# Transformer layer with two attentions, state-write updates, MLP and LoRA output

A Trainium2 kernel in raw Bass, and a series of changes to it. Each change is traced through the code, then its result is given.

The kernel runs B * S = 1024 tokens as NT = 8 tiles of 128 rows, with one hand-written instruction stream per engine and semaphores as the only ordering between them. The first loop loads a tile of `x` and a tile of weights, takes the weights' signs on the scalar engine, sums their absolute values on the vector engine and normalises `x`. A sign-weight attention over A_KV = 8 key-value heads follows, splitting queries into `hi_st` and `lo_st`, which DMAs stack into `q_op`. `residual` then adds the attention output to `x` and normalises it tile by tile, with the gpsimd engine computing the reciprocal standard deviations, before a second, rotary attention. The last loop runs two state writes, an MLP and a low-rank output projection for each tile.

## The inputs

The reference program's inputs, by name, type and shape:

~~~text
x: float32 [2, 512, 1024]
pos_BxS: int32 [2, 512]
ctx_1024: float32 [2, 1024, 256]
L0_attn_q_weight: float32 [1024, 1024]
L0_attn_q_scale: float32 [1024]
L0_attn_k_weight: float32 [256, 1024]
L0_attn_k_scale: float32 [256]
L0_attn_v_weight: float32 [256, 1024]
L0_attn_v_scale: float32 [256]
L0_attn_o_weight: float32 [1024, 1024]
L0_attn_o_scale: float32 [1024]
L0_xattn_attn_read_w: float32 [256, 3, 4]
L0_xattn_attn_read_g: float32 [768]
L0_xattn_attn_read_b: float32 [768]
L0_xattn_qkv_w: float32 [3, 256, 256]
L0_xattn_attn_wod_w: float32 [264, 256]
L0_xattn_attn_wab_w: float32 [112, 256]
L0_xattn_attn_wab_b: float32 [112]
L0_xattn_attn_du_w: float32 [256, 8]
L0_xattn_attn_du_b: float32 [256]
L0_xattn_mlp_read_w: float32 [256, 2, 4]
L0_xattn_mlp_read_g: float32 [512]
L0_xattn_mlp_read_b: float32 [512]
L0_xattn_mlp_wod_w: float32 [264, 1024]
L0_xattn_mlp_wab_w: float32 [112, 1024]
L0_xattn_mlp_wab_b: float32 [112]
L0_xattn_mlp_du_w: float32 [256, 8]
L0_xattn_mlp_du_b: float32 [256]
L0_ffn_gate: float32 [8, 16]
L0_ffn_kernel: float32 [1024, 1024]
L0_ffn_bias: float32 [1024]
L0_ffn_lora_A: float32 [16, 32, 1024]
L0_ffn_lora_B: float32 [16, 1024, 32]
L0_ffn_lora_A_shared: float32 [32, 1024]
L0_ffn_lora_B_shared: float32 [1024, 32]
~~~

## The kernel

This version passes the check below. Parts that the changes do not touch are left out, as marked.

~~~python
from contextlib import ExitStack
import numpy as np
import concourse.bass as bass
from concourse import mybir
F32 = mybir.dt.float32
F32R = mybir.dt.float32r
F16 = mybir.dt.float16
BF16 = mybir.dt.bfloat16
I32 = mybir.dt.int32
ALU = mybir.AluOpType
ACT = mybir.ActivationFunctionType
AX_X = mybir.AxisListType.X
ds = bass.ds
P = 128
B, S, D = 2, 512, 1024
T = B * S
NT = T // P
KC = D // P
QT = S // P
LN_EPS = 1e-5
A_HD, A_KV = 32, 8
A_REP = D // A_HD // A_KV
KVD = A_KV * A_HD
QKV = D + 2 * KVD
A_SCALE = float(1.0 / np.sqrt(A_HD))
A_MAX = 3 * A_HD
A_ROWS = A_MAX + 2
V_GAIN = 64.0
H, C, RH = 256, 4, 16
HS, DR, M = H // RH, 8, 1024
X_NH = 16
X_HD = H // X_NH
HALF = X_HD // 2
HC = P // C
NQ = 4
X_QUADS = X_NH // NQ
X_MAX = 4 * X_HD
X_SCALE = float(1.0 / np.sqrt(X_HD))
N_A = (C - 1) * RH
N_AB = 2 * N_A + RH
N_Z = H + N_A
N_W = H + N_AB + DR
SSM_EPS = 1e-5
N_LORA, RANK = 16, 32
# ... lines 45 to 47 left out
MAGIC = 1.5 * 2.0 ** 23
TWO_PI = 2 * np.pi
# ... lines 50 to 52 left out
ROPE_INV = (np.float32(1) / np.power(np.float32(10000), np.arange(HALF, dtype=np.float32) / np.float32(HALF))).astype(np.float32)
COLS = {}
# ... lines 55 to 58 left out
N_COLS = _at
ROWS = {}
# ... lines 61 to 64 left out
N_ROWS = _at
N_SCALES = KVD + D
def build_program(nc, d, out, stop=9):
    ctx = ExitStack()
    with ctx:
        def sb(name, shape, dt=F32):
            return ctx.enter_context(nc.sbuf_tensor(name, shape, dt))
        def sem(name):
            return ctx.enter_context(nc.semaphore(name))
        def scratch(name, shape):
            return nc.dram_tensor(name, shape, F32).ap()
        psum = ctx.enter_context(nc.psum_tensor("psum", [P, 8, 512], F32))
# ... lines 77 to 120 left out
        trig_n, trig_r = (region_p[:, _o + n * 2 * NT * HALF:_o + (n + 1) * 2 * NT * HALF].rearrange("p (k t f) -> p k t f", k=2, f=HALF)
                          for n in range(2))
        q_op = [sb(f"q_op{u}", [P, A_REP, S], F32R) for u in range(2)]
        kr = sb("kr", [P, 2 * NQ * S], F32R)
        k_op = [kr[:, u * S:(u + 1) * S] for u in range(2)]
# ... lines 126 to 129 left out
        kx_op = [kr[:, u * NQ * S:(u + 1) * NQ * S].rearrange("p (j n) -> p j n", j=NQ) for u in range(2)]
        st = sb("st", [P, 2, 2, 6])
        mv = sb("mv", [P, 2, 2])
        ve = sb("ve", [P, 2, 1])
        rstd = sb("rstd", [P, 2, 1])
# ... lines 135 to 158 left out
        rope_a = yn[:, 2 * H:3 * H]
        mvs = sb("mvs", [P, 2 * NT])
        ves = sb("ves", [P, 1])
        rstds = sb("rstds", [P, NT])
        st3 = sb("st3", [P, 3, 2, 6])
# ... lines 164 to 166 left out
        _w = [region_p[:, n * D:(n + 1) * D] for n in range(4)] + [region_w[:, 3 * S + n * D:3 * S + (n + 1) * D] for n in range(4)]
        h_in, h_mid, h_out, tanh_b, mlpT_f, out_t, abar, bbar = _w
        mlpT = mlpT_f.rearrange("p (f n) -> p f n", f=KC)
        h_a = region_w[:, 0:3 * H]
        z_b, e_b = region_w[:, 3 * H:3 * H + N_Z], region_w[:, 3 * H + N_Z:3 * H + 2 * N_Z]
        b_skip = abar[:, 3 * H:4 * H]
        sp_b = sb("sp_b", [P, N_Z])
        ab_b, r_b, rc_b = bbar[:, 3 * H:3 * H + 64], bbar[:, 3 * H + 64:3 * H + 64 + N_A], bbar[:, 3 * H + 128:3 * H + 128 + N_A]
        yT = v_g[:].rearrange("p b t e -> p (b t e)").rearrange("p (k n) -> p k n", k=2)
        low = sb("low", [DR, P])
        ax = bbar[:, 3 * H + 192:3 * H + 192 + R2]
        axT = region_w[0:R2, 3 * H + 2 * N_Z:3 * H + 2 * N_Z + P]
        lora_in = region_a[:, :].rearrange("p (s n) -> p s n", s=2 * R4)
        gate_b = region_w[:, 0:R4 * NT * RANK].rearrange("p (k n) -> p k n", k=R4)
        gate_a = region_w[:, R4 * NT * RANK:R4 * NT * RANK + NT * R8]
        a_eff = region_p[:, 0:KC * NT * RANK].rearrange("p (b c r) -> p b c r", b=NT, c=KC)
        b_eff = region_p[:, 2 * D:4 * D].rearrange("p (m n) -> p m n", m=2)
        a_scr = scratch("a_scr", [NT, P, KC * RANK])
        b_scr = scratch("b_scr", [NT * RANK, D])
        k_scr = scratch("k_scr", [2, B, KVD, S])
        qk_scr = scratch("qk_scr", [2, 2, H, T])
        y_scr = scratch("y_scr", [H, T])
        s_const = sem("const_loaded")
        block = ctx.enter_context(nc.Block())
        x_slot = [sem(f"x_slot{u}_loaded") for u in range(2)]
        w_qkv_loaded, w_o_loaded = sem("w_qkv_loaded"), sem("w_o_loaded")
        sign_q_done, sign_o_done = sem("sign_q_done"), sem("sign_o_done")
        abs_taken, abs_done = sem("abs_taken"), sem("abs_done")
        made = sem("constants_made")
        ln_step, ln_rstd = sem("ln_step"), sem("ln_rstd")
        xn_ready = sem("xn_ready")
        xT_done, xT_hi, xT_free = sem("xT_done"), sem("xT_hi"), sem("xT_free")
        means_done, c_ready = sem("weight_means_done"), sem("scales_ready")
        k_mm, k_hi_ready, k_lo_ready , k_stored = sem("k_mm"), sem("k_hi_ready"), sem("k_lo_ready"), sem("k_stored")
        v_mm, v_ready = sem("v_mm"), sem("v_ready")
        ang_step, trig_done = sem("ang_step"), sem("trig_done")
        q_mm, q_hi_ready, q_lo_ready = sem("q_mm"), sem("q_hi_ready"), sem("q_lo_ready")
        q_stacked = [sem(f"q_stacked{u}") for u in range(2)]
        k_loaded = [sem(f"k_loaded{u}") for u in range(2)]
        m_loaded = [sem(f"m_loaded{u}") for u in range(2)]
# ... lines 207 to 213 left out
        x_again = [sem(f"x_again{u}") for u in range(2)]
        op_mm, y0_ready, x1_ready = sem("op_mm"), sem("y0_ready"), sem("x1_ready")
        l_step, l_rstd, h_ready = sem("l_step"), sem("l_rstd"), sem("h_ready")
        hT_mm, hT_ready, y_mm = sem("hT_mm"), sem("hT_ready"), sem("y_mm")
        y_step, y_rstd, yn_ready = sem("y_step"), sem("y_rstd"), sem("yn_ready")
        ynT_mm, ynT_ready, qkv_mm = sem("ynT_mm"), sem("ynT_ready"), sem("qkv_mm")
        rope_step, vx_ready, rT_mm, r_hi, r_lo, qk_stored = (sem(n) for n in (
# ... lines 221 to 229 left out
        W = {n: sem(n) for n in (
            "w_mm", "low_ready", "du_mm", "z_ready", "az_ready", "e_ready", "l_ready", "sp_ready", "r_step",
            "da_ready", "abar_ready", "ha_ready", "b_step", "hn_ready")}
        h2T_mm, h2T_ready, y2_mm = sem("h2T_mm"), sem("h2T_ready"), sem("y2_mm")
        y2_step, y2_rstd, y2n_ready = sem("y2_step"), sem("y2_rstd"), sem("y2n_ready")
        y2T_mm, y2T_ready, gu_mm, tanh_ready, g_ready, mlp_ready = (sem(n) for n in (
            "y2T_mm", "y2T_ready", "gu_mm", "tanh_ready", "g_ready", "mlp_ready"))
        x2_ready, f_step, f_rstd, xf_ready = (sem(n) for n in ("x2_ready", "f_step", "f_rstd", "xf_ready"))
        fT_mm, fT_ready, ax_mm, ax_ready, axT_mm, axT_ready, f_mm, o_step, out_ready, out_stored = (sem(n) for n in (
            "fT_mm", "fT_ready", "ax_mm", "ax_ready", "axT_mm", "axT_ready", "f_mm", "o_step", "out_ready", "out_stored"))
        xatt_free = sem("a_finished")
        XI = X_QUADS * B
        NI = A_KV * B
        @block.sync
        def _(sp):
            sp.dma_start(cols[:], d["cols"]).then_inc(s_const, 16)
            sp.dma_start(rows[:], d["rows"]).then_inc(s_const, 16)
            sp.dma_start(scale_rows, d["scale_rows"]).then_inc(s_const, 16)
            sp.dma_start(pos_i[:], d["pos"]).then_inc(s_const, 16)
            sp.sem_inc(xT_done, 2)
            sp.sem_inc(sign_q_done, 1)
            sp.sem_inc(sign_o_done, 1)
            with sp.Fori(0, NT // 2) as it:
                for u in range(2):
                    i = it * 2 + u
                    sp.wait_ge(xT_done, i + 1)
                    sp.dma_start(x_in[:, u, :], d["x"][ds(i * P, P), :]).then_inc(x_slot[u], 16)
                    sp.wait_ge(sign_q_done, i + 1)
                    sp.wait_ge(abs_done, 2 * i + 1)
                    sp.dma_start(w_in_qkv, d["wT"][ds(i * P, P), 0:QKV]).then_inc(w_qkv_loaded, 16)
                    sp.wait_ge(sign_o_done, i + 1)
                    sp.wait_ge(abs_done, 2 * i + 2)
                    sp.dma_start(w_in_o, d["wT"][ds(i * P, P), QKV:QKV + D]).then_inc(w_o_loaded, 16)
            for n in range(4):
                b, m = n // 2, n % 2
                sp.wait_ge(k_hi_ready, n + 1)
                sp.wait_ge(k_lo_ready, n + 1)
                for part in range(2):
                    sp.dma_start(k_scr[part, b, m * P:(m + 1) * P, :], (hi_st, lo_st)[part][:].bitcast(F32)).then_inc(k_stored, 16)
            sp.wait_ge(k_stored, 2 * 16 * 4)
            sp.wait_ge(made, 16)
            sp.wait_ge(abs_done, 2 * NT + 2)
            sp.wait_ge(xT_done, NT + 2)
            for r in range(R4):
                sp.dma_start(lora_in[:, r, :], d["lora_a"][r]).then_inc(lora_loaded, 16)
                sp.dma_start(lora_in[:, R4 + r, :], d["lora_b"][r]).then_inc(lora_loaded, 16)
            sp.dma_start(gate_a, d["gate_a"]).then_inc(lora_loaded, 16)
            sp.dma_start(gate_b, d["gate_b"]).then_inc(lora_loaded, 16)
# ... lines 278 to 285 left out
            def stack_q(g, b):
# ... lines 287 to 293 left out
                for part in range(3):
                    src = (hi_st, hi_st, lo_st)[part]
                    for j in range(A_REP):
                        sp.dma_start(q_op[b][part * A_HD:(part + 1) * A_HD, j, :].bitcast(F32),
                                     src[j * A_HD:(j + 1) * A_HD, :].bitcast(F32)).then_inc(q_stacked[b], 16)
            def stack_m(g, b):
                i = g * 2 + b
                sp.wait_ge(m_hi_ready, i + 1)
                sp.wait_ge(m_lo_ready, i + 1)
                for r, src in ((A_MAX, m_hi), (A_MAX + 1, m_lo)):
                    sp.dma_start(q_op[b][r:r + 1].rearrange("o j n -> o (j n)").bitcast(F32), src[:].bitcast(F32)).then_inc(m_loaded[b], 16)
# ... lines 305 to 319 left out
            def load_x(i, u):
                sp.dma_start(x_in[:, u, :], d["x"][ds(i * P, P), :] if not isinstance(i, int) else d["x"][i * P:(i + 1) * P, :]).then_inc(x_again[u], 16)
# ... lines 322 to 329 left out
            with sp.Fori(0, NT // 2 - 1) as it:
                for u in range(2):
                    i = it * 2 + u
                    sp.wait_ge(x1_ready, i + 1)
                    load_x(i + 2, u)
                    store_qk(i)
# ... lines 336 to 356 left out
            def store_y(qd, b):
                i = qd * 2 + b
                sp.wait_ge(xatt_ready, i + 1)
                for j in range(NQ):
                    sp.dma_start(y_scr[ds(qd * NQ * X_HD + j * X_HD, X_HD), b * S:(b + 1) * S], att[j * 32:j * 32 + X_HD, :]).then_inc(y_stored, 16)
# ... lines 362 to 398 left out
        def _(pool):
# ... lines 400 to 421 left out
            with pool.Fori(0, NT // 2) as it:
                for u in range(2):
                    i = it * 2 + u
                    pool.wait_ge(ln_step, 4 * i + 4)
                    pool.tensor_tensor(rstd[:, u, :], ve[:, u, :], minus_half[:, 0:1], ALU.pow).then_inc(ln_rstd, 1)
            if stop < 2:
                return
            def values(g, b):
                i = g * 2 + b
                pool.wait_ge(pv_done, 4 * i + 4)
                pool.tensor_copy(v_g[:, b], v_all[:, b * QT:(b + 1) * QT, ds(g * A_HD, A_HD)]).then_inc(vg_ready, 1)
# ... lines 433 to 442 left out
            pool.wait_ge(v_ready, NT + 2)
            values(0, 0)
            values(0, 1)
            with pool.Fori(0, A_KV - 1) as g:
                normalise(g, 0)
                values(g + 1, 0)
                normalise(g, 1)
                values(g + 1, 1)
            normalise(A_KV - 1, 0)
            normalise(A_KV - 1, 1)
            if stop < 3:
                return
            pool.wait_ge(att_lo_ready, NI + 1)
            pool.wait_ge(pv_done, 8 + QT * NI)
            pool.sem_inc(xatt_free, 1)
            pool.memset(v_x, 0.0).then_inc(vx_zero, 1)
            with pool.Fori(0, NT) as i:
                pool.wait_ge(l_step, 4 * i + 4)
                pool.tensor_tensor(rstds[:, ds(i, 1)], ves[:], minus_half[:, 0:1], ALU.pow).then_inc(l_rstd, 1)
                pool.wait_ge(y_step, 10 * i + 10)
                pool.tensor_tensor(rs3[:], ve3[:], minus_half[:, 0:3], ALU.pow).then_inc(y_rstd, 1)
            if stop < 4:
                return
            pool.wait_ge(y_rstd, NT)
            pool.memset(kr[X_MAX:P, :].bitcast(F32), 0.0).then_inc(k_ones, 1)
            pool.wait_ge(k_ones, 1)
            pool.memset(kr[X_MAX:X_MAX + 2, :].bitcast(F32), 1.0).then_inc(k_ones, 1)
            def x_values(qd, b):
                i = qd * 2 + b
                pool.wait_ge(xpv_done, 4 * i + 4)
                pool.tensor_copy(v_q[:, b], v_x[:, b * QT:(b + 1) * QT, ds(qd * NQ * 32, NQ * 32)]).then_inc(xv_ready, 1)
            def x_normalise(qd, b):
                i = qd * 2 + b
                pool.wait_ge(xden_rec, i + 1)
                pool.wait_ge(y_stored, 16 * NQ * i + 16)
                pool.tensor_tensor(att, o_sb, den_sb, ALU.mult).then_inc(xatt_ready, 1)
# ... lines 479 to 493 left out
            def write(k, i, h):
                n = 2 * i + k
                h3 = h.rearrange("p (s r c) -> p s r c", s=HS, r=RH)
                a3 = abar[:, 0:3 * H].rearrange("p (s r c) -> p s r c", s=HS, r=RH)
                pool.wait_ge(W["sp_ready"], n + 1)
                pool.tensor_tensor(a3, sp_b[:, 0:H].rearrange("p (s r) -> p s r", s=HS).unsqueeze(3).broadcast_to([P, HS, RH, C - 1]),
                                   sp_b[:, H:].rearrange("p (r c) -> p r c", r=RH).unsqueeze(1).broadcast_to([P, HS, RH, C - 1]),
                                   ALU.mult).then_inc(W["da_ready"], 1)
                pool.wait_ge(W["abar_ready"], n + 1)
                pool.tensor_tensor(h_a.rearrange("p (s r c) -> p s r c", s=HS, r=RH), h3[:, :, :, 0:C - 1], a3,
                                   ALU.mult).then_inc(W["ha_ready"], 1)
            with pool.Fori(0, NT) as i:
                write(0, i, h_in)
                pool.wait_ge(y2_step, 5 * i + 5)
                pool.tensor_tensor(rs3[:, 0:2], ve3[:, 0:2], minus_half[:, 0:2], ALU.pow).then_inc(y2_rstd, 1)
                write(1, i, h_mid)
                pool.wait_ge(f_step, 4 * i + 4)
                pool.tensor_tensor(rstd[:, 0, :], ves[:], minus_half[:, 0:1], ALU.pow).then_inc(f_rstd, 1)
        @block.scalar
        def _(act):
            with act.Fori(0, NT // 2) as it:
                for u in range(2):
                    i = it * 2 + u
                    act.wait_ge(w_qkv_loaded, 16 * (i + 1))
                    act.activation(sign_qkv[:, ds(i, 1), :], w_in_qkv.unsqueeze(1), ACT.Sign).then_inc(sign_q_done, 1)
                    act.wait_ge(w_o_loaded, 16 * (i + 1))
                    act.activation(sign_o[:, ds(i, 1), :], w_in_o.unsqueeze(1), ACT.Sign).then_inc(sign_o_done, 1)
                    act.wait_ge(xT_done, i + 3)
                    for h in range(2):
# ... lines 523 to 532 left out
            for k in range(2):
                act.activation(trig[:, k], trig_r[:, k], ACT.Sin).then_inc(trig_done, 1)
            act.wait_ge(trig_done, 2)
            act.activation(trig[:, 2], trig[:, 0], ACT.Copy, scale=-1.0).then_inc(trig_done, 1)
            if stop < 2:
                return
            act.wait_ge(k_stored, 128)
            for r in range(R4):
                act.wait_ge(lora_mm, r + 1)
                act.activation(a_eff[:, :, :, r * R8:(r + 1) * R8],
                               psum[:, r, :].rearrange("p (c b r) -> p b c r", c=KC, b=NT), ACT.Copy).then_inc(lora_ready, 1)
            act.wait_ge(lora_stored, 16 * (NT + 2))
            act.sem_inc(pv_done, 8)
            def q_hi(g, b, first=False):
                i = g * 2 + b
                act.wait_ge(q_mm, i + 1)
                if not first:
                    act.wait_ge(q_stacked[1 - b], 16 * 3 * A_REP * (g + b))
                act.activation(hi_st[:], psum[:, 0, :], ACT.Identity, scale=c_q[:, ds(g, 1)]).then_inc(q_hi_ready, 1)
            def max_hi(g, b, first=False):
                i = g * 2 + b
                act.wait_ge(mT_done, i + 1)
                if not first:
                    act.wait_ge(m_loaded[1 - b], 32 * (g + b))
                act.activation(m_hi[:], psum[0:16, 1, 0:P], ACT.Copy).then_inc(m_hi_ready, 1)
            def exps(g, b, kts):
                i = g * 2 + b
                for kt in kts:
                    act.wait_ge(pv_done, 4 * i + kt + 7)
                    for j in range(A_REP):
                        n = 4 * kt + j
                        act.wait_ge(st_mm, 16 * i + n + 33)
                        act.activation(prob[:, kt % 2, j, :], psum[:, 4 + n % 2, :], ACT.Exp, scale=A_SCALE).then_inc(p_ready, 1)
            def copy_out(g, b, first=False):
                i = g * 2 + b
# ... lines 568 to 572 left out
            def att_hi(g, b):
                i = g * 2 + b
                act.wait_ge(att_ready, i + 1)
                act.activation(attT_hi[:, ds(g, 1), b * S:(b + 1) * S], att.unsqueeze(1), ACT.Copy).then_inc(att_hi_ready, 1)
# ... lines 577 to 650 left out
            def write(k, i):
                n = 2 * i + k
                act.wait_ge(W["w_mm"], n + 3)
                act.activation(low[:], psum[0:DR, 1, 0:P], ACT.Copy).then_inc(W["low_ready"], 1)
                act.wait_ge(W["az_ready"], n + 1)
                act.activation(e_b, e_b, ACT.Exp, scale=-1.0).then_inc(W["e_ready"], 1)
                act.wait_ge(W["e_ready"], n + 1)
                act.activation(e_b, e_b, ACT.Ln, bias=1.0).then_inc(W["l_ready"], 1)
                act.wait_ge(W["da_ready"], n + 1)
                act.activation(abar[:, 0:3 * H], abar[:, 0:3 * H], ACT.Exp, scale=-1.0).then_inc(W["abar_ready"], 1)
            g0, b0 = COLS["g2"][0], COLS["b2"][0]
            with act.Fori(0, NT) as i:
# ... lines 663 to 676 left out
                act.wait_ge(ax_mm, i + 1)
                act.activation(ax, psum[:, 5, 0:R2], ACT.Copy).then_inc(ax_ready, 1)
                act.wait_ge(axT_mm, i + 1)
                act.activation(axT, psum[0:R2, 5, 256:256 + P], ACT.Copy).then_inc(axT_ready, 1)
        @block.vector
        def _(dve):
            dve.memset(w_abs, 0.0).then_inc(abs_done, 2)
            dve.wait_ge(s_const, 64)
            dve.tensor_copy(pos_f[:], pos_i[:]).then_inc(ang_step, 1)
            dve.wait_ge(ang_step, 1)
# ... lines 687 to 690 left out
            def link(ins):
                nonlocal n_step
                ins.then_inc(ang_step, 1)
                n_step += 1
                dve.wait_ge(ang_step, n_step)
            for k in range(2):
                n, r = trig_n[:, k], trig_r[:, k]
                link(dve.tensor_scalar(n, ang, float(1 / TWO_PI), 0.25 * k, ALU.mult, ALU.add))
                link(dve.tensor_scalar(n, n, MAGIC, None, ALU.add))
                link(dve.tensor_scalar(n, n, -MAGIC, None, ALU.add))
                link(dve.scalar_tensor_tensor(r, n, -TP1, ang, ALU.mult, ALU.add))
                link(dve.scalar_tensor_tensor(r, n, -TP2, r, ALU.mult, ALU.add))
                link(dve.scalar_tensor_tensor(r, n, -TP3, r, ALU.mult, ALU.add))
                link(dve.tensor_scalar(r, r, float(k * np.pi / 2), 3.1415925, ALU.add, ALU.min))
                link(dve.tensor_scalar(r, r, -3.1415925, None, ALU.max))
            dve.sem_inc(trig_done, 1)
            with dve.Fori(0, NT // 2) as it:
                for u in range(2):
                    i = it * 2 + u
                    dve.wait_ge(x_slot[u], 16 * (it + 1))
                    for h in range(2):
                        dve.bn_stats(st[:, u, h, :], x_in[:, u, h * 512:(h + 1) * 512]).then_inc(ln_step, 1)
                    dve.wait_ge(ln_step, 4 * i + 2)
                    dve.bn_aggr(mv[:, u, :], st[:, u]).then_inc(ln_step, 1)
                    dve.wait_ge(ln_step, 4 * i + 3)
                    dve.tensor_scalar(ve[:, u, :], mv[:, u, 1:2], LN_EPS, None, ALU.add).then_inc(ln_step, 1)
                    dve.wait_ge(ln_rstd, i + 1)
                    dve.tensor_scalar(x_in[:, u, :], x_in[:, u, :], mv[:, u, 0:1], rstd[:, u, 0:1],
                                      ALU.subtract, ALU.mult).then_inc(xn_ready, 1)
                    dve.wait_ge(sign_q_done, i + 2)
                    dve.tensor_scalar(w_in_qkv.bitcast(I32), w_in_qkv.bitcast(I32), 0x7FFFFFFF, None, ALU.bitwise_and).then_inc(abs_taken, 1)
                    dve.wait_ge(sign_o_done, i + 2)
                    dve.tensor_scalar(w_in_o.bitcast(I32), w_in_o.bitcast(I32), 0x7FFFFFFF, None, ALU.bitwise_and).then_inc(abs_taken, 1)
                    dve.wait_ge(abs_done, 2 * i + 2)
                    dve.wait_ge(abs_taken, 2 * i + 2)
                    dve.tensor_tensor(w_abs[:, 0:QKV], w_in_qkv, w_abs[:, 0:QKV], ALU.add).then_inc(abs_done, 1)
                    dve.tensor_tensor(w_abs[:, QKV:], w_in_o, w_abs[:, QKV:], ALU.add).then_inc(abs_done, 1)
                    for h in range(2):
                        dve.wait_ge(xT_hi, 2 * i + h + 1)
                        dve.tensor_tensor(xnT_lo[:, 4 * h:4 * h + 4, ds(i * P, P)],
# ... lines 731 to 757 left out
            def q_lo(g, b):
                i = g * 2 + b
                dve.wait_ge(q_hi_ready, i + 1)
                dve.scalar_tensor_tensor(lo_st[:], psum[:, 0, :], c_q[:, ds(g, 1)], hi_st[:].bitcast(F32), ALU.mult, ALU.subtract).then_inc(q_lo_ready, 1)
            def maxima(g, b):
                i = g * 2 + b
                for n in range(16):
                    dve.wait_ge(s_mm, 16 * i + n + 1)
                    dve.tensor_reduce(m_neg[:, b, n:n + 1], psum[:, 2 + n % 2, :], AX_X, ALU.max, negate=True).then_inc(s_max, 1)
            def max_lo(g, b):
                i = g * 2 + b
                dve.wait_ge(m_hi_ready, i + 1)
                dve.tensor_tensor(m_lo[:], psum[0:16, 1, 0:P], m_hi[:].bitcast(F32), ALU.subtract).then_inc(m_lo_ready, 1)
            def invert(g, b):
                i = g * 2 + b
                dve.wait_ge(o_copied, 2 * i + 2)
                dve.reciprocal(den_sb, den_sb).then_inc(den_rec, 1)
# ... lines 775 to 791 left out
                step(g, 1, g + 1, 0, g + 1)
            step(A_KV - 1, 0, A_KV - 1, 1, None)
            step(A_KV - 1, 1, None, None, None)
            invert(A_KV - 1, 1)
            if stop < 3:
                return
            dve.wait_ge(trig_done, 4)
            def residual(i, u, use, h_done):
                for h in range(2):
                    dve.wait_ge(op_mm, 2 * i + h + 1)
                    if h == 0 and h_done is not None:
                        dve.wait_ge(hT_mm, h_done)
                    dve.scalar_tensor_tensor(y0[:, h * 512:(h + 1) * 512], psum[:, h, :], 1.0 / V_GAIN, c_o[:, h * 512:(h + 1) * 512],
                                             ALU.mult, ALU.mult).then_inc(y0_ready, 1)
                dve.wait_ge(y0_ready, 2 * i + 4)
                dve.wait_ge(x_again[u], 16 * use)
                dve.tensor_tensor(x1[:, ds(i, 1), :], y0.unsqueeze(1), x_in[:, u:u + 1, :], ALU.add).then_inc(x1_ready, 1)
                dve.wait_ge(x1_ready, i + 1)
                for h in range(2):
                    dve.bn_stats(st[:, 0, h, :], x1[:, ds(i, 1), h * 512:(h + 1) * 512]).then_inc(l_step, 1)
                dve.wait_ge(l_step, 4 * i + 2)
                dve.bn_aggr(mvs[:, ds(2 * i, 2)], st[:, 0]).then_inc(l_step, 1)
                dve.wait_ge(l_step, 4 * i + 3)
                dve.tensor_scalar(ves[:], mvs[:, ds(2 * i + 1, 1)], LN_EPS, None, ALU.add).then_inc(l_step, 1)
                dve.wait_ge(l_rstd, i + 1)
                dve.tensor_scalar(h_st, x1[:, ds(i, 1), :].rearrange("p o n -> p (o n)"), mvs[:, ds(2 * i, 1)], rstds[:, ds(i, 1)],
                                  ALU.subtract, ALU.mult).then_inc(h_ready, 1)
            def read(i):
                dve.wait_ge(y_mm, i + 1)
                y = [psum[:, 4 + h, 0:4 * 3 * HC].rearrange("p (c o n) -> p c o n", c=4, o=3) for h in range(2)]
                for o in range(3):
                    for h in range(2):
                        dve.bn_stats(st3[:, o, h, :], y[h][:, :, o, :]).then_inc(y_step, 1)
                dve.wait_ge(y_step, 10 * i + 6)
                for o in range(3):
                    dve.bn_aggr(mv3[:, o, :], st3[:, o]).then_inc(y_step, 1)
                dve.wait_ge(y_step, 10 * i + 9)
                dve.tensor_scalar(ve3[:], mv3[:, :, 1], LN_EPS, None, ALU.add).then_inc(y_step, 1)
                dve.wait_ge(y_rstd, i + 1)
                dve.wait_ge(rT_mm, i + 1)
                for o in range(3):
                    for h in range(2):
                        dve.tensor_scalar(yn[:, o * H + h * P:o * H + (h + 1) * P].rearrange("p (c n) -> p c n", c=4), y[h][:, :, o, :],
                                          mv3[:, o, 0:1], rs3[:, o:o + 1], ALU.subtract, ALU.mult).then_inc(yn_ready, 1)
            def rope(i):
                dve.wait_ge(qkv_mm, i + 1)
                qk = psum[:, 2, :].rearrange("p (h e f) -> p h e f", e=2, f=HALF)
                to = rot.rearrange("p (h e f) -> p h e f", e=2, f=HALF)
                other = rope_a.rearrange("p (h f) -> p h f", f=HALF)
                def angle(k):
                    return trig[:, k, ds(i, 1), :].broadcast_to([P, 2 * X_NH, HALF])
                for e in range(2):
                    dve.tensor_tensor(to[:, :, e, :], qk[:, :, e, :], angle(1), ALU.mult).then_inc(rope_step, 1)
                for e in range(2):
                    dve.tensor_tensor(other, qk[:, :, 1 - e, :], angle(0 if e else 2), ALU.mult).then_inc(rope_step, 1)
                    dve.wait_ge(rope_step, 6 * i + 9 + 2 * e)
                    dve.tensor_tensor(to[:, :, e, :], to[:, :, e, :], other, ALU.add).then_inc(rope_step, 1)
                    dve.wait_ge(rope_step, 6 * i + 10 + 2 * e)
            def split(i):
                dve.wait_ge(r_hi, i + 1)
                dve.tensor_tensor(lo_st[:], psum[:, 4, :], hi_st[:].bitcast(F32), ALU.subtract).then_inc(r_lo, 1)
# ... lines 853 to 871 left out
            def x_maxima(qd, b):
                i = qd * 2 + b
                for n in range(16):
                    dve.wait_ge(xs_mm, 16 * i + n + 1)
                    dve.tensor_reduce(m_neg[:, b, n:n + 1], psum[:, 2 + n % 2, 0:(n % QT + 1) * P], AX_X, ALU.max, negate=True).then_inc(xs_max, 1)
            def x_max_lo(qd, b):
                i = qd * 2 + b
                dve.wait_ge(xm_hi, i + 1)
                dve.tensor_tensor(m_lo[:], psum[0:16, 1, 0:P], m_hi[:].bitcast(F32), ALU.subtract).then_inc(xm_lo, 1)
            def x_invert(qd, b):
                i = qd * 2 + b
                dve.wait_ge(xo_copied, 2 * i + 4)
                dve.reciprocal(den_sb, den_sb).then_inc(xden_rec, 1)
# ... lines 885 to 903 left out
            def write(k, i, h, to):
                n = 2 * i + k
                wab = rows[:, slice(*ROWS[f"wab{k + 1}"])]
                mid = [HS, RH, C - 1]
                h4 = h.rearrange("p (s r c) -> p s r c", s=HS, r=RH)
                to4 = to.rearrange("p (s r c) -> p s r c", s=HS, r=RH)
                o2 = psum[:, 0, 0:H].rearrange("p (s r) -> p s r", s=HS)
                bb3 = bbar[:, 0:3 * H].rearrange("p (s r c) -> p s r c", s=HS, r=RH)
                bs2 = b_skip.rearrange("p (s r) -> p s r", s=HS)
                dve.wait_ge(W["du_mm"], n + 1)
                dve.tensor_tensor(z_b[:, 0:H], psum[:, 1, H:2 * H], rows[:, slice(*ROWS[f"du{k + 1}"])], ALU.add).then_inc(W["z_ready"], 1)
                dve.tensor_tensor(z_b[:, H:], psum[:, 0, H:N_Z], wab[:, 0:N_A], ALU.add).then_inc(W["z_ready"], 1)
                dve.tensor_tensor(ab_b, psum[:, 0, N_Z:H + N_AB], wab[:, N_A:], ALU.add).then_inc(W["z_ready"], 1)
                dve.wait_ge(W["z_ready"], 3 * n + 3)
                dve.scalar_tensor_tensor(e_b, z_b, -1.0, z_b, ALU.mult, ALU.max).then_inc(W["az_ready"], 1)
                dve.wait_ge(W["l_ready"], n + 1)
                dve.scalar_tensor_tensor(sp_b[:], z_b, 0.0, e_b, ALU.max, ALU.add).then_inc(W["sp_ready"], 1)
                dve.wait_ge(W["sp_ready"], n + 1)
                dve.tensor_scalar(rc_b, sp_b[:, H:], SSM_EPS, None, ALU.add).then_inc(W["r_step"], 1)
                dve.wait_ge(W["r_step"], 3 * n + 1)
                dve.reciprocal(rc_b, rc_b).then_inc(W["r_step"], 1)
                dve.wait_ge(W["r_step"], 3 * n + 2)
                dve.scalar_tensor_tensor(r_b, ab_b[:, 0:N_A], -1.0, rc_b, ALU.mult, ALU.mult).then_inc(W["r_step"], 1)
                dve.tensor_tensor(bs2, sp_b[:, 0:H].rearrange("p (s r) -> p s r", s=HS),
                                  ab_b[:, N_A:].unsqueeze(1).broadcast_to([P, HS, RH]), ALU.mult).then_inc(W["b_step"], 1)
                dve.wait_ge(W["b_step"], 4 * n + 1)
                dve.tensor_tensor(bs2, bs2, o2, ALU.mult).then_inc(W["b_step"], 1)
                dve.wait_ge(W["b_step"], 4 * n + 2)
                dve.tensor_tensor(to4[:, :, :, C - 1], h4[:, :, :, C - 1], bs2, ALU.add).then_inc(W["hn_ready"], 1)
                dve.wait_ge(W["abar_ready"], n + 1)
                dve.wait_ge(W["r_step"], 3 * n + 3)
                dve.scalar_tensor_tensor(bbar[:, 0:3 * H].rearrange("p (s n) -> p s n", s=HS), abar[:, 0:3 * H].rearrange("p (s n) -> p s n", s=HS),
                                         -1.0, r_b.unsqueeze(1).broadcast_to([P, HS, N_A]), ALU.add, ALU.mult).then_inc(W["b_step"], 1)
                dve.wait_ge(W["b_step"], 4 * n + 3)
                dve.tensor_tensor(bb3, bb3, o2.unsqueeze(3).broadcast_to([P] + mid), ALU.mult).then_inc(W["b_step"], 1)
                dve.wait_ge(W["b_step"], 4 * n + 4)
                dve.wait_ge(W["ha_ready"], n + 1)
                dve.tensor_tensor(to4[:, :, :, 0:C - 1], h_a.rearrange("p (s r c) -> p s r c", s=HS, r=RH), bb3, ALU.add).then_inc(W["hn_ready"], 1)
            dve.sem_inc(out_stored, 16)
            with dve.Fori(0, NT) as i:
                x1_t = x1[:, ds(i, 1), :].rearrange("p o n -> p (o n)")
                dve.tensor_scalar(h_in, x1_t, mvs[:, ds(2 * i, 1)], rstds[:, ds(i, 1)], ALU.subtract, ALU.mult).then_inc(h2_ready, 1)
                dve.wait_ge(h2_ready, i + 1)
                write(0, i, h_in, h_mid)
                dve.wait_ge(y2_mm, i + 1)
                y = psum[:, 4, :].rearrange("p (c o n) -> p c o n", c=KC, o=2)
                for o in range(2):
                    dve.bn_stats(st3[:, o, 0, :], y[:, :, o, :]).then_inc(y2_step, 1)
                dve.wait_ge(y2_step, 5 * i + 2)
                for o in range(2):
                    dve.bn_aggr(mv3[:, o, :], st3[:, o, 0, :]).then_inc(y2_step, 1)
                dve.wait_ge(y2_step, 5 * i + 4)
                dve.tensor_scalar(ve3[:, 0:2], mv3[:, 0:2, 1], LN_EPS, None, ALU.add).then_inc(y2_step, 1)
                dve.wait_ge(y2_rstd, i + 1)
                for o in range(2):
                    dve.tensor_scalar(yn[:, o * H:(o + 1) * H].rearrange("p (c n) -> p c n", c=KC), y[:, :, o, :],
                                      mv3[:, o, 0:1], rs3[:, o:o + 1], ALU.subtract, ALU.mult).then_inc(y2n_ready, 1)
                dve.wait_ge(tanh_ready, i + 1)
                t2 = tanh_b.rearrange("p (h n) -> p h n", h=2)
                dve.scalar_tensor_tensor(t2, t2, 1.0, psum[:, 6:8, :], ALU.add, ALU.mult).then_inc(g_ready, 1)
                dve.wait_ge(g_ready, i + 1)
                dve.scalar_tensor_tensor(mlpT_f.rearrange("p (h n) -> p h n", h=2), t2, 0.5, psum[:, 2:4, :], ALU.mult, ALU.mult).then_inc(mlp_ready, 1)
                write(1, i, h_mid, h_out)
                dve.wait_ge(W["hn_ready"], 4 * i + 4)
                dve.tensor_tensor(x1_t, x1_t, h_out, ALU.add).then_inc(x2_ready, 1)
                dve.wait_ge(x2_ready, i + 1)
                for h in range(2):
                    dve.bn_stats(st[:, 0, h, :], x1[:, ds(i, 1), h * 512:(h + 1) * 512]).then_inc(f_step, 1)
                dve.wait_ge(f_step, 4 * i + 2)
                dve.bn_aggr(mv[:, 0, :], st[:, 0]).then_inc(f_step, 1)
                dve.wait_ge(f_step, 4 * i + 3)
                dve.tensor_scalar(ves[:], mv[:, 0, 1:2], LN_EPS, None, ALU.add).then_inc(f_step, 1)
                dve.wait_ge(f_rstd, i + 1)
                dve.tensor_scalar(h_out, x1_t, mv[:, 0, 0:1], rstd[:, 0, 0:1], ALU.subtract, ALU.mult).then_inc(xf_ready, 1)
                dve.wait_ge(f_mm, i + 2)
                dve.wait_ge(out_stored, 16 * i + 16)
                o3 = out_t.rearrange("p (h n) -> p h n", h=2)
                dve.tensor_tensor(o3, psum[:, 6:8, :], rows[:, slice(*ROWS["bias"])].rearrange("p (h n) -> p h n", h=2), ALU.add).then_inc(o_step, 1)
                dve.wait_ge(o_step, i + 1)
                dve.tensor_tensor(out_t, out_t, x1_t, ALU.add).then_inc(out_ready, 1)
        @block.tensor
        def _(pe):
            pe.sem_inc(xT_free, 4)
            pe.wait_ge(made, 11)
            with pe.Fori(0, NT // 2) as it:
                for u in range(2):
# ... lines 990 to 1002 left out
            mm.then_inc(means_done, 1)
            pe.wait_ge(sign_q_done, NT + 1)
            pe.wait_ge(xT_free, 2 * NT + 4)
            def project(bank, width, weights, tokens, swap=False):
# ... lines 1007 to 1042 left out
            def queries(g, b, first=False):
                i = g * 2 + b
                if not first:
                    pe.wait_ge(q_lo_ready, i)
                project(0, S, lambda c: sign_qkv[:, c, ds(g * P, P)], slice(b * S, (b + 1) * S)).then_inc(q_mm, 1)
            def scores(g, b):
                i = g * 2 + b
                pe.wait_ge(q_stacked[b], 16 * 3 * A_REP * (g + 1))
                pe.wait_ge(k_loaded[b], 48 * (g + 1))
                for j in range(A_REP):
                    for qt in range(QT):
                        n = j * QT + qt
# ... lines 1055 to 1063 left out
            def shifted(g, b, kt):
                i = g * 2 + b
                for j in range(A_REP):
                    n = 4 * kt + j
                    pe.wait_ge(p_ready, 16 * i + n + 1)
                    mm = pe.matmul(psum[:, 4 + n % 2, :], k_op[b][0:A_ROWS, kt * P:(kt + 1) * P], q_op[b][0:A_ROWS, j, :],
                                   start=True, stop=True).then_inc(st_mm, 1)
            def values(g, b, kt):
                i = g * 2 + b
                pe.wait_ge(p_ready, 16 * i + 4 * kt + 6)
                for j in range(A_REP):
                    pe.matmul(psum[j * 32:(j + 1) * 32, 6, :], v_g[:, b, kt, :], prob[:, kt % 2, j, :], start=(kt == 0), stop=(kt == QT - 1))
                for j in range(A_REP):
                    mm = pe.matmul(psum[j * 32:(j + 1) * 32, 7, :], ones32[:], prob[:, kt % 2, j, :], start=(kt == 0), stop=(kt == QT - 1))
                mm.then_inc(pv_done, 1)
# ... lines 1079 to 1121 left out
            def turn(bank, src, n, done):
                for c in range(n):
                    mm = pe.transpose(psum[:, bank + c // 4, (c % 4) * P:(c % 4 + 1) * P], src[:, c * P:(c + 1) * P], ident[:])
                mm.then_inc(done, 1)
# ... lines 1126 to 1223 left out
            def write(k, i, lhs, w, chunks):
                n = 2 * i + k
                for c in range(chunks):
                    pe.matmul(psum[:, 0, 0:H + N_AB], lhs[:, c, :], w[:, c, 0:H + N_AB], start=(c == 0), stop=(c == chunks - 1))
                for c in range(chunks):
                    mm = pe.matmul(psum[0:DR, 1, 0:P], w[:, c, H + N_AB:], lhs[:, c, :], start=(c == 0), stop=(c == chunks - 1))
                mm.then_inc(W["w_mm"], 1)
                pe.wait_ge(W["low_ready"], n + 1)
                pe.matmul(psum[:, 1, H:2 * H], low[:], du[k], start=True, stop=True).then_inc(W["du_mm"], 1)
# ... lines 1233 to 1235 left out
            with pe.Fori(0, NT) as i:
# ... lines 1237 to 1248 left out
                    for f in range(KC):
                        for k in range(2):
                            mm = pe.matmul(psum[:, bank + f // 4, (f % 4) * P:(f % 4 + 1) * P], ctx_w[:, n, k, f * P:(f + 1) * P], ynT[:, 2 * n + k, :],
                                           start=(k == 0), stop=(k == 1))
                mm.then_inc(gu_mm, 1)
                pe.wait_ge(mlp_ready, i + 1)
                write(1, i, mlpT, write2, KC)
                pe.wait_ge(xf_ready, i + 1)
                turn(2, h_out, KC, fT_mm)
                pe.wait_ge(fT_ready, 2 * i + 2)
                pe.wait_ge(lo_loaded, 32 * i + 32)
                for c in range(KC):
                    mm = pe.matmul(psum[:, 5, 0:R2], hT[:, c, :], lora_at[:, c, :], start=(c == 0), stop=(c == KC - 1))
                mm.then_inc(ax_mm, 1)
                for h in range(2):
                    for c in range(KC):
                        pe.matmul(psum[:, 6 + h, :], hT[:, c, :], kern[:, c, h * 512:(h + 1) * 512], start=(c == 0), stop=False)
                pe.wait_ge(ax_ready, i + 1)
                pe.transpose(psum[0:R2, 5, 256:256 + P], ax, ident[:]).then_inc(axT_mm, 1)
                pe.wait_ge(axT_ready, i + 1)
                for h in range(2):
                    mm = pe.matmul(psum[:, 6 + h, :], axT, lora_bt[0:R2, h * 512:(h + 1) * 512], start=False, stop=True)
                mm.then_inc(f_mm, 1)
def kernel(**inputs):
    import concourse.bacc as bacc
    from concourse.bass_utils import run_bass_kernel_spmd
    nc = bacc.Bacc("TRN2", target_bir_lowering=False, num_devices=1)
    arrays = {"in_" + n: v for n, v in lay_out(inputs).items()}
    dram = {n[3:]: nc.dram_tensor(n, a.shape, mybir.dt.from_np(a.dtype), kind="ExternalInput").ap() for n, a in arrays.items()}
    out = nc.dram_tensor("out", (T, D), F32, kind="ExternalOutput").ap()
    build_program(nc, dram, out)
    r = run_bass_kernel_spmd(nc, [arrays], core_ids=[0])
    return r.results[0]["out"].reshape(B, S, D)
def lay_out(inputs):
    a = {n: np.asarray(v) for n, v in inputs.items()}
# ... lines 1284 to 1325 left out
~~~

## The check

Each version is built for the chip and then run in the instruction-level simulator with its race detector on. The run must end, and the outputs must be finite and agree with the reference within bounds. A version can fail by a data race (a PSUM bank conflict among them), a semaphore race, a deadlock, NaN or inf, wrong values, a read of memory that it has not written, or a refusal by the build. The simulator fills memory that was never written with NaN and refuses most reads of bytes that still belong to an earlier tile.

## Change 1, to the kernel above

~~~diff
--- before.py
+++ after.py
@@ -254,10 +254,8 @@
                     i = it * 2 + u
                     sp.wait_ge(xT_done, i + 1)
                     sp.dma_start(x_in[:, u, :], d["x"][ds(i * P, P), :]).then_inc(x_slot[u], 16)
-                    sp.wait_ge(sign_q_done, i + 1)
                     sp.wait_ge(abs_done, 2 * i + 1)
                     sp.dma_start(w_in_qkv, d["wT"][ds(i * P, P), 0:QKV]).then_inc(w_qkv_loaded, 16)
-                    sp.wait_ge(sign_o_done, i + 1)
                     sp.wait_ge(abs_done, 2 * i + 2)
                     sp.dma_start(w_in_o, d["wT"][ds(i * P, P), QKV:QKV + D]).then_inc(w_o_loaded, 16)
             for n in range(4):
~~~

The change removes the sync engine's waits on `sign_q_done` and `sign_o_done` before it reloads `w_in_qkv` and `w_in_o`, leaving only the waits on `abs_done`. Two things are to be checked: whether the remaining `abs_done` waits order each reload after the Sign activation that reads the same buffer, and whether `2 * i + 1` and `2 * i + 2` each count the add that last reads the buffer being refilled.

The vector engine waits for `sign_q_done` and `sign_o_done` at `i + 2` before it masks `w_in_qkv` and `w_in_o` in place. Both counters keep their seed of 1 from `sp.sem_inc`, so `i + 2` is reached by tile `i`'s own Sign. Both adds of that tile stand behind `dve.wait_ge(abs_taken, 2 * i + 2)`, which counts both masks. An increment of `abs_done` by tile `i`'s adds therefore follows both Sign reads of tile `i`, and a reload that waits for it follows them too.

The first memset gives `abs_done` 2, and each tile's adds give 2 more. Tile `i - 1` carries the counter from 2i to 2i + 1 with its `QKV` add and to 2i + 2 with its output add. The Trainium skill's PSUM page calls the vector queue strict FIFO, and the adds stand in that order. So `2 * i + 1` covers the last read of `w_in_qkv`, and `2 * i + 2` covers that of `w_in_o`. For `i = 0` the memset alone meets both.

Verdict: it passes the check.

Result: the version passed the check.

## Change 2, to the kernel above

This one passes the check and is taken as given; a later change starts from it.

~~~diff
--- before.py
+++ after.py
@@ -181,6 +181,10 @@
         gate_a = region_w[:, R4 * NT * RANK:R4 * NT * RANK + NT * R8]
         a_eff = region_p[:, 0:KC * NT * RANK].rearrange("p (b c r) -> p b c r", b=NT, c=KC)
         b_eff = region_p[:, 2 * D:4 * D].rearrange("p (m n) -> p m n", m=2)
+        def wait_apart(eng, semaphore, value):
+            value = eng.to_reg(value)
+            eng.wait_ge(s_const, 64)
+            eng.wait_ge(semaphore, value)
         a_scr = scratch("a_scr", [NT, P, KC * RANK])
         b_scr = scratch("b_scr", [NT * RANK, D])
         k_scr = scratch("k_scr", [2, B, KVD, S])
@@ -949,7 +953,7 @@
                 y = psum[:, 4, :].rearrange("p (c o n) -> p c o n", c=KC, o=2)
                 for o in range(2):
                     dve.bn_stats(st3[:, o, 0, :], y[:, :, o, :]).then_inc(y2_step, 1)
-                dve.wait_ge(y2_step, 5 * i + 2)
+                wait_apart(dve, y2_step, 5 * i + 2)
                 for o in range(2):
                     dve.bn_aggr(mv3[:, o, :], st3[:, o, 0, :]).then_inc(y2_step, 1)
                 dve.wait_ge(y2_step, 5 * i + 4)
@@ -966,10 +970,10 @@
                 write(1, i, h_mid, h_out)
                 dve.wait_ge(W["hn_ready"], 4 * i + 4)
                 dve.tensor_tensor(x1_t, x1_t, h_out, ALU.add).then_inc(x2_ready, 1)
-                dve.wait_ge(x2_ready, i + 1)
+                wait_apart(dve, x2_ready, i + 1)
                 for h in range(2):
                     dve.bn_stats(st[:, 0, h, :], x1[:, ds(i, 1), h * 512:(h + 1) * 512]).then_inc(f_step, 1)
-                dve.wait_ge(f_step, 4 * i + 2)
+                wait_apart(dve, f_step, 4 * i + 2)
                 dve.bn_aggr(mv[:, 0, :], st[:, 0]).then_inc(f_step, 1)
                 dve.wait_ge(f_step, 4 * i + 3)
                 dve.tensor_scalar(ves[:], mv[:, 0, 1:2], LN_EPS, None, ALU.add).then_inc(f_step, 1)
@@ -1263,7 +1267,7 @@
                 for h in range(2):
                     for c in range(KC):
                         pe.matmul(psum[:, 6 + h, :], hT[:, c, :], kern[:, c, h * 512:(h + 1) * 512], start=(c == 0), stop=False)
-                pe.wait_ge(ax_ready, i + 1)
+                wait_apart(pe, ax_ready, i + 1)
                 pe.transpose(psum[0:R2, 5, 256:256 + P], ax, ident[:]).then_inc(axT_mm, 1)
                 pe.wait_ge(axT_ready, i + 1)
                 for h in range(2):
~~~

## Change 3, on top of change 2

~~~diff
--- before.py
+++ after.py
@@ -258,10 +258,8 @@
                     i = it * 2 + u
                     sp.wait_ge(xT_done, i + 1)
                     sp.dma_start(x_in[:, u, :], d["x"][ds(i * P, P), :]).then_inc(x_slot[u], 16)
-                    sp.wait_ge(sign_q_done, i + 1)
                     sp.wait_ge(abs_done, 2 * i + 1)
                     sp.dma_start(w_in_qkv, d["wT"][ds(i * P, P), 0:QKV]).then_inc(w_qkv_loaded, 16)
-                    sp.wait_ge(sign_o_done, i + 1)
                     sp.wait_ge(abs_done, 2 * i + 2)
                     sp.dma_start(w_in_o, d["wT"][ds(i * P, P), QKV:QKV + D]).then_inc(w_o_loaded, 16)
             for n in range(4):
@@ -461,7 +459,7 @@
             pool.sem_inc(xatt_free, 1)
             pool.memset(v_x, 0.0).then_inc(vx_zero, 1)
             with pool.Fori(0, NT) as i:
-                pool.wait_ge(l_step, 4 * i + 4)
+                pool.wait_ge(l_step, 5 * i + 5)
                 pool.tensor_tensor(rstds[:, ds(i, 1)], ves[:], minus_half[:, 0:1], ALU.pow).then_inc(l_rstd, 1)
                 pool.wait_ge(y_step, 10 * i + 10)
                 pool.tensor_tensor(rs3[:], ve3[:], minus_half[:, 0:3], ALU.pow).then_inc(y_rstd, 1)
@@ -714,7 +712,7 @@
                     dve.wait_ge(x_slot[u], 16 * (it + 1))
                     for h in range(2):
                         dve.bn_stats(st[:, u, h, :], x_in[:, u, h * 512:(h + 1) * 512]).then_inc(ln_step, 1)
-                    dve.wait_ge(ln_step, 4 * i + 2)
+                    wait_apart(dve, ln_step, 4 * i + 2)
                     dve.bn_aggr(mv[:, u, :], st[:, u]).then_inc(ln_step, 1)
                     dve.wait_ge(ln_step, 4 * i + 3)
                     dve.tensor_scalar(ve[:, u, :], mv[:, u, 1:2], LN_EPS, None, ALU.add).then_inc(ln_step, 1)
@@ -810,13 +808,14 @@
                 dve.wait_ge(y0_ready, 2 * i + 4)
                 dve.wait_ge(x_again[u], 16 * use)
                 dve.tensor_tensor(x1[:, ds(i, 1), :], y0.unsqueeze(1), x_in[:, u:u + 1, :], ALU.add).then_inc(x1_ready, 1)
-                dve.wait_ge(x1_ready, i + 1)
+                wait_apart(dve, x1_ready, i + 1)
                 for h in range(2):
                     dve.bn_stats(st[:, 0, h, :], x1[:, ds(i, 1), h * 512:(h + 1) * 512]).then_inc(l_step, 1)
-                dve.wait_ge(l_step, 4 * i + 2)
-                dve.bn_aggr(mvs[:, ds(2 * i, 2)], st[:, 0]).then_inc(l_step, 1)
-                dve.wait_ge(l_step, 4 * i + 3)
-                dve.tensor_scalar(ves[:], mvs[:, ds(2 * i + 1, 1)], LN_EPS, None, ALU.add).then_inc(l_step, 1)
+                wait_apart(dve, l_step, 5 * i + 2)
+                dve.bn_aggr(mv[:, 0, :], st[:, 0]).then_inc(l_step, 1)
+                dve.wait_ge(l_step, 5 * i + 3)
+                dve.tensor_copy(mvs[:, ds(2 * i, 2)], mv[:, 0, :]).then_inc(l_step, 1)
+                dve.tensor_scalar(ves[:], mv[:, 0, 1:2], LN_EPS, None, ALU.add).then_inc(l_step, 1)
                 dve.wait_ge(l_rstd, i + 1)
                 dve.tensor_scalar(h_st, x1[:, ds(i, 1), :].rearrange("p o n -> p (o n)"), mvs[:, ds(2 * i, 1)], rstds[:, ds(i, 1)],
                                   ALU.subtract, ALU.mult).then_inc(h_ready, 1)
@@ -826,7 +825,7 @@
                 for o in range(3):
                     for h in range(2):
                         dve.bn_stats(st3[:, o, h, :], y[h][:, :, o, :]).then_inc(y_step, 1)
-                dve.wait_ge(y_step, 10 * i + 6)
+                wait_apart(dve, y_step, 10 * i + 6)
                 for o in range(3):
                     dve.bn_aggr(mv3[:, o, :], st3[:, o]).then_inc(y_step, 1)
                 dve.wait_ge(y_step, 10 * i + 9)
~~~

The change drops the sync engine's sign waits, moves more vector waits to `wait_apart`, and has `residual` aggregate into `mv` and copy to `mvs`, with five `l_step` increments per tile. Two things are to be checked: whether every `l_step` target matches five increments and orders the `mvs` copy before `h_st` uses it, and whether `abs_done` alone keeps reloads behind the Sign reads.

`residual` now carries five `l_step` increments per tile: two `bn_stats`, `bn_aggr`, `tensor_copy` and `tensor_scalar`. From 5i, `5 * i + 2` covers both statistics, and `5 * i + 3` covers `mv` before the copy and the `ves` line read it. The gpsimd target `5 * i + 5` covers the copy into `mvs` and the write of `ves`. Its power then raises `l_rstd` to `i + 1`, which the vector engine awaits before `h_st` reads `mvs`. The next tile's `bn_aggr` stands behind the same wait, after both readers of `mv`. The other moved targets keep their counts: `ln_step` has 2 of 4, `x1_ready` 1 of 1 and `y_step` 6 of 10.

On the weights, the masks wait for the sign counters at `i + 2`, and both adds wait for `abs_taken` at `2 * i + 2`. The memset's 2 and two adds per tile bring `abs_done` to 2i + 1 and 2i + 2 through tile `i - 1`'s adds. The reloads of tile `i` ask for exactly those numbers, so each follows tile `i - 1`'s Signs and the add that last read its buffer.

Verdict: it passes the check.

Result: the version passed the check.

## Change 4, to the kernel above

~~~diff
--- before.py
+++ after.py
@@ -457,7 +457,7 @@
             pool.sem_inc(xatt_free, 1)
             pool.memset(v_x, 0.0).then_inc(vx_zero, 1)
             with pool.Fori(0, NT) as i:
-                pool.wait_ge(l_step, 4 * i + 4)
+                pool.wait_ge(l_step, 5 * i + 5)
                 pool.tensor_tensor(rstds[:, ds(i, 1)], ves[:], minus_half[:, 0:1], ALU.pow).then_inc(l_rstd, 1)
                 pool.wait_ge(y_step, 10 * i + 10)
                 pool.tensor_tensor(rs3[:], ve3[:], minus_half[:, 0:3], ALU.pow).then_inc(y_rstd, 1)
~~~

The change raises the gpsimd wait before the `rstds` power from `4 * i + 4` to `5 * i + 5` on `l_step` and edits nothing else. Two things are to be checked: whether `residual` raises `l_step` to `5 * i + 5` before it waits on `l_rstd` for the same tile, and whether `ves` holds tile `i`'s value when the gpsimd engine reads it.

`residual` puts `.then_inc(l_step, 1)` on four instructions per tile: two `bn_stats`, one `bn_aggr` and the `tensor_scalar` that writes `ves`. Its own targets, `4 * i + 2` and `4 * i + 3`, use the same stride of four. For tile 0 the counter stands at 4 once `ves` is written. The gpsimd line now asks for 5 * 0 + 5 = 5. The vector engine's fifth increment would be the first `bn_stats` of tile 1, and that stands behind `dve.wait_ge(l_rstd, i + 1)` and the `h_st` line of tile 0.

`ves` does hold tile 0's value at count 4, and the vector engine cannot overwrite it while it waits. The data is in place, but the gpsimd engine does not get to read it.

The circle closes in two steps. The vector engine needs `l_rstd` at 1, and the increment hangs on the power into `rstds`. That power needs `l_step` at 5, and the fifth increment needs the vector engine to pass `l_rstd`. The counters stay at 4 and 0, and neither engine moves again.

Verdict: it deadlocks.

Result: the version deadlocked.

~~~text
DeadlockException: Deadlock detected!
simulate(): machine quiescent with 14 timeline(s) still parked — deadlock:
  Core 0: DVE waits for PL, PL waits for DVE.
  The program has branches, so an instruction said to be still to come may never run.
  Core 0: DVE is stuck at I-2486 (TensorScalarPtr, kernel.py:817): l_rstd (Sem160) is 0 and must be >= 1. PL I-762 (TensorTensor, kernel.py:461) would add 1, but comes 1 instruction after I-6168, where PL is stuck.
  Core 0: PL is stuck at I-
~~~
